# A change to a kernel

A Trainium2 kernel in raw Bass. Each change is traced through the code before it is run; then its result is given, and at the end why.

## The inputs

From the reference program:

~~~python
kernel_name = 'mk_gnn_preln_d4_gnn_r16_e0aee0'
~~~

The reference program's inputs, by name, type and shape:

~~~text
x: float32 [6250, 16]
src: int32 [206250]
dst: int32 [206250]
edge_attr_16: float32 [206250, 16]
edge_attr_6: float32 [206250, 6]
L0_gnn_W_gcn: float32 [16, 48]
L0_gnn_W1: float32 [48, 32]
L0_gnn_b1: float32 [32]
L0_gnn_W2: float32 [32, 16]
L0_gnn_b2: float32 [16]
L1_gnn_W1: float32 [6, 64]
L1_gnn_b1: float32 [64]
L1_gnn_W2: float32 [64, 256]
L1_gnn_b2: float32 [256]
L1_gnn_bias: float32 [16]
L1_gnn_gamma: float32 [16]
L1_gnn_beta: float32 [16]
L2_gnn_W1: float32 [64, 32]
L2_gnn_b1: float32 [64]
L2_gnn_W2: float32 [16, 64]
L2_gnn_b2: float32 [16]
L3_gnn_W_msg: float32 [16, 256]
L3_gnn_b_msg: float32 [256]
L3_gnn_W_attn: float32 [16, 256]
L3_gnn_b_attn: float32 [256]
~~~

## The kernel

This version passes the check below. Parts that the changes do not touch are left out, as marked.

~~~python
from contextlib import ExitStack
import concourse.bass as bass
from concourse import mybir
from concourse.alu_op_type import AluOpType as ALU
F32 = mybir.dt.float32
BF16 = mybir.dt.bfloat16
F16 = mybir.dt.float16
I32 = mybir.dt.int32
ACT = mybir.ActivationFunctionType
AX = mybir.AxisListType
P = 128
N = 6250
C = -(-N // P)
NP = C * P
E = 206250
L = -(-E // P)
D = 16
J = 26
NB = L // J
QB = 4
LQ = 440
NQ = P * LQ
NBQ = LQ // QB
EQ = P * L // 4
RW = 32
# ... lines 26 to 28 left out
T2 = 18
# ... lines 30 to 35 left out
NBLK = 8
GW = 4
NPIECE = 3
GP = 3
JP = J - GP * GW
# ... lines 41 to 45 left out
    def do(self, ins):
        ins.then_inc(self.sem, 1)
        self.n += 1
        return self.n
    def wait(self, n):
        self.eng.wait_ge(self.sem, self.base + n)
    def sync(self):
        self.eng.wait_ge(self.sem, self.base + self.n)
    def to(self, ins):
        self.do(ins)
        self.sync()
# ... lines 57 to 64 left out
def gnn_kernel(nc, a, out):
    ctx = ExitStack()
    def sb(name, shape, dt=F32, c=ctx):
        return c.enter_context(nc.sbuf_tensor(name, shape, dt))
# ... lines 69 to 74 left out
    tab = [dram(f"tab{k}", ((NP, NP, NP, 2 * NP)[k], (D, 2 * D, T2, 2 * D)[k])) for k in range(4)]
# ... lines 76 to 85 left out
    with ctx:
        ident = sb("ident", [P, P])
# ... lines 88 to 95 left out
        same = sb("same", [P, L])
# ... lines 97 to 100 left out
        edges_of = sb("edges_of", [P, LQ], I32)
        void = sb("void", [P, LQ, 4])
        void_src = sb("void_src", [P, LQ, 4], I32)
# ... lines 104 to 107 left out
        src_lo = sb("src_lo", [P, L])
        src_hi = sb("src_hi", [P, L])
# ... lines 110 to 119 left out
        through = sb("through", [P, P])
# ... lines 121 to 123 left out
        srci = sb("srci", [P, L], I32)
# ... lines 125 to 165 left out
        class At:
            def __init__(self, k, i=None):
                self.k, self.i, self.b = k, i, k % 2
            def of(self, per, more):
                return self.k * per + more if self.i is None else self.i * (2 * per) + (self.k * per + more)
            def half(self, per, more):
                return self.k // 2 * per + more if self.i is None else self.i * per + (self.k // 2 * per + more)
            def cols(self, size=J, more=0):
                return bass.ds(self.of(size, more), size)
            def plus(self, d):
                return At(self.k + d, self.i)
        def walk(e, n, step, ch=None, per=0, head=0, tail=2):
            for k in range(head):
                step(At(k))
            with e.Fori(0, (n - head - tail) // 2) as i:
                if ch:
                    ch.loop(i, 2 * per)
                step(At(head, i))
                step(At(head + 1, i))
            if ch:
                ch.end((n - head - tail) // 2)
            for k in range(n - tail, n):
                step(At(k))
# ... lines 189 to 191 left out
        c, sbl, psl, seml = stage("prep")
# ... lines 193 to 474 left out
        def turn_wait(e, s, value):
            e.wait_ge(s, value)
            e.sem_inc(s_turns, 1)
        def indices(idx, b):
            return bass.IndirectOffsetOnAxis(ap=idx[:, b:b + 1], axis=0)
# ... lines 480 to 529 left out
        c, sbl, psl, seml = stage("gcn")
# ... lines 531 to 605 left out
                    def ahead(at, g):
                        mask(at, g)
                        nxt, g = (at, g + 2) if g + 2 < GP else (at.plus(1), g + 2 - GP)
                        if nxt.k < NB:
                            chosen(nxt, g)
# ... lines 611 to 714 left out
        c, sbl, psl, seml = stage("gcn_nodes")
        with c:
            G = 7
# ... lines 718 to 789 left out
        c, sbl, psl, seml = stage("nnconv")
# ... lines 791 to 795 left out
        JN = J - GN * GW
        NG = -(-J // 4)
        with c:
# ... lines 799 to 823 left out
            with nc.Block() as block:
# ... lines 825 to 865 left out
                def _(e):
                    def gather(at):
# ... lines 868 to 871 left out
                        for j in range(JN):
                            e.indirect_dma_start(out=got[at.b][:, j, :], out_offset=None, in_=tab[1],
                                                 in_offset=indices(idx[at.b], j)).then_inc(s_got[at.b], 16)
                    walk(e, NB, gather, head=2)
                @block.tensor
                def _(e):
# ... lines 878 to 888 left out
                    def matrices(at, g):
                        rounds = -(-min(2 * g + 2, JJ) * P // WT)
                        turn_wait(e, s_relu, at.of(2 * QT, 2 * rounds + 2))
                        turn_wait(e, s_msg, at.of(NG, g + 1))
                        to = pw[(at.b * NG + g) % 2]
                        for j in range(2 * g, min(2 * g + 2, JJ)):
                            mm = [e.matmul(to[:, t * 512 + (j - 2 * g) * 256:t * 512 + (j - 2 * g + 1) * 256],
                                           tT[at.b][t * H1:(t + 1) * H1, j * P:(j + 1) * P], W2[t * H1:(t + 1) * H1, :],
                                           start=True, stop=True) for t in range(2)]
                        for t in range(2):
                            mm[t].then_inc(s_edge[t], 1)
                    def summed(at, g):
# ... lines 901 to 903 left out
                        for n in range(NC):
                            for part in range(NPIECE):
                                mm = e.matmul(pacc[:, :],
# ... lines 907 to 910 left out
                    def picked(at, g):
# ... lines 912 to 914 left out
                        for j in range(GW):
                            at_col = q * GW * 2 * D + j * 2 * D
                            mm = e.matmul(psel[:, at_col:at_col + 2 * D], held[q][:, j * P:(j + 1) * P], pick2[:, :],
                                          start=True, stop=True)
                        mm.then_inc(s_sel, 1)
                    def step(at):
                        nxt = at.plus(1)
# ... lines 922 to 942 left out
                def _(e):
# ... lines 944 to 958 left out
                    def step(at):
# ... lines 960 to 974 left out
                def _(e):
# ... lines 976 to 999 left out
                    def ahead(at, g):
                        mask(at, g)
                        if at.k < NB - 1:
                            chosen(at.plus(1), g)
# ... lines 1004 to 1020 left out
                    def step(at):
# ... lines 1022 to 1044 left out
        c, sbl, psl, seml = stage("bn")
# ... lines 1046 to 1091 left out
        c, sbl, psl, seml = stage("quads")
        with c:
# ... lines 1094 to 1116 left out
            with nc.Block() as block:
# ... lines 1118 to 1131 left out
                def _(e):
# ... lines 1133 to 1136 left out
                    for q in range(C):
                        e.indirect_dma_start(out=quad_rows, out_offset=indices(first_quad, q), in_=row[:, q, :],
                                             in_offset=None, bounds_check=NQ - 1, oob_is_err=False).then_inc(s_put, 16)
                @block.tensor
                def _(e):
# ... lines 1142 to 1148 left out
                    e.transpose(pc[:, 0:3], shifted[:, :], ident[0:3, 0:3]).then_inc(s_back, 1)
# ... lines 1150 to 1244 left out
        c, sbl, psl, seml = stage("sheaf")
        H2 = 64
        JH = J // 2
        NR = 4
        PAIR = 64
        HH = NHI // 2
        QS = LQ // NB
        QR = LQ - NB * QS
        with c:
            line_at = [sbl(f"line_at{b}", [P, QS], I32) for b in range(2)]
            line = [sbl(f"line{b}", [P, QS, 4, RW]) for b in range(2)]
            rest_at = sbl("rest_at", [P, QR], I32)
            rest = sbl("rest", [P, QR, 4, RW])
# ... lines 1258 to 1262 left out
            idx = [sbl(f"idx{b}", [P, J], I32) for b in range(2)]
# ... lines 1264 to 1268 left out
            got = [sbl(f"got{b}", [P, J, PAIR]) for b in range(2)]
# ... lines 1270 to 1283 left out
            run = [sbl(f"run{b}", [P, J, D]) for b in range(2)]
            from_src = sbl("from_src", [P, C, D])
            banks = ExitStack()
            lows = [sb(f"sheaf_lows{q}", [P, JH, P], BF16, banks) for q in range(2)]
            hot_lo = sb("sheaf_hot_lo", [P, JH, P], BF16, banks)
            wide = [[sb(f"sheaf_wide{b}{q}", [P, NPIECE, JH, P], BF16, banks) for q in range(2)] for b in range(2)]
            hot_hi = [sb(f"sheaf_hot_hi{q}", [P, NHI], BF16, banks) for q in range(NR)]
            pg, pv, pacc = ([ps(f"sheaf_{n}{q}", [P, 512], banks) for q in range(2)] for n in ("g", "v", "acc"))
# ... lines 1292 to 1299 stand in the diff
            line_rows = quad_lines.rearrange("(p l) f -> p l f", p=P)
            s_begun, s_got_l, s_got_r, s_st, s_kept = (seml(f"{n}0", f"{n}1") for n in ("begun", "got_l", "got_r", "st", "kept"))
            s_got = (s_got_l, s_got_r)
# ... lines 1303 to 1306 left out
            JA = 2 * parts[0][1]
            with nc.Block() as block:
                @block.sync
                def _(e):
# ... lines 1311 to 1320 left out
                    e.dma_start(b2.rearrange("k (n f) -> k n f", f=D),
                                a["L2_gnn_b2"][:, None, :].to_broadcast([1, 2 * JH, D])).then_inc(s_w, 16)
                    def load_begun(at):
                        e.dma_start(begun[at.b][:, :, :], start_rows[:, at.cols(), :]).then_inc(s_begun[at.b], 16)
                    def put_lines(at):
# ... lines 1326 to 1333 stand in the diff
                            turn_wait(e, s_begT, at.of(1, 4))
                            load_begun(at.plus(5))
# ... lines 1336 to 1341 left out
                    for part in range(NPIECE):
                        e.dma_start(b2_rows[part:part + 1, :], b2_parts[:, part, :]).then_inc(s_w, 16)
                    for b in range(3):
                        e.wait_ge(s_begT, b + 1)
                        load_begun(At(b + 2))
# ... lines 1347 to 1353 stand in the diff
                @block.gpsimd
# ... lines 1355 to 1397 stand in the diff
                    e.sem_inc(s_acc, NR)
                    def turned(at, g):
                        q = (at.b * NG + g) % 2
                        turn_wait(e, s_gTc, at.of(NG, g + 1))
                        e.transpose(pg[q][:, 0:P], got[at.b][:, 2 * g:2 * g + 2, :].rearrange("p t f -> p (t f)"),
                                    ident[:, :]).then_inc(s_gT, 1)
# ... lines 1404 to 1411 left out
                    def vectors(at, g):
                        q = (at.b * NG + g) % 2
                        turn_wait(e, s_zc, at.of(NG, g + 3))
                        for j in range(2):
# ... lines 1416 to 1420 left out
                            mm = e.matmul(pv[half][:, col * 2 * D:(col + 1) * 2 * D],
                                          zT[q][:, j * P:(j + 1) * P], W2[:, :],
                                          start=False, stop=False, skip_group_check=True)
                        mm.then_inc(s_used, 1)
                    def phase(at, part, sums=()):
                        groups = range(*parts[part])
                        steps, sums = len(groups) + 2, list(sums)
                        if part == 0:
                            turn_wait(e, s_held, at.of(1, 1))
                        n = 16 * (JA, J - JA)[part]
                        turn_wait(e, s_got[part][at.b], at.half(n, n))
# ... lines 1432 to 1437 left out
                    def add(at, j):
                        half, col = divmod(j, JH)
                        if col == 0:
                            turn_wait(e, s_wide, at.of(2, half + 1))
                        turn_wait(e, s_hot, at.of(J, j + 1))
                        for part in range(NPIECE):
                            for k in range(2):
                                mm = e.matmul(pacc[k][:, 0:HH], wide[at.b][half][:, part, col, :],
                                              hot_hi[(at.b * J + j) % NR][:, k * HH:(k + 1) * HH],
                                              start=False, stop=False, skip_group_check=True)
                        mm.then_inc(s_acc, 1)
                    def step(at):
# ... lines 1450 to 1464 left out
                def _(e):
# ... lines 1466 to 1468 left out
                    def low_digits(at, half):
                        if at.k > 0:
                            e.wait_ge(s_lo, at.of(2, half - 1))
                        e.copy(lows[half][:, :, :],
                               src_lo[:, bass.ds(at.of(J, half * JH), JH)][:, :, None].to_broadcast([P, JH, P])).then_inc(s_lows, 1)
# ... lines 1474 to 1498 left out
                    def begins(at):
                        e.wait_ge(s_begun[at.b], at.half(16, 16))
                        if at.k > 0:
                            e.wait_ge(s_scan, at.of(1, 0))
                            e.copy(begunT[at.b][:, :, 0], heldT[1 - at.b][:, :, J]).then_inc(s_begT_part, 1)
                        e.copy(same_h[:, :, 1:], same[:, None, at.cols()].to_broadcast([P, T2, J])).then_inc(s_begT_part, 1)
                        e.copy(begunT[at.b][:, :, 1:], begun[at.b].rearrange("p j f -> p f j")).then_inc(s_begT, 1)
                    def held(at):
                        e.wait_ge(s_scan, at.of(1, 1))
                        e.copy(got[at.b][:, :, T2:2 * T2], heldT[at.b][:, :, 1:].rearrange("p f j -> p j f")).then_inc(s_held, 1)
                    def runs_of(at):
                        if at.k > 0:
                            e.wait_ge(s_run, at.of(1, 0))
                        e.copy(same_r[:, :, 1:], same[:, None, at.cols()].to_broadcast([P, D, J])).then_inc(s_same, 1)
                    def put_out(at):
                        e.wait_ge(s_run, at.of(1, 1))
                        e.wait_ge(s_kept[at.b], at.half(1, 1))
                        e.copy(run[at.b][:, :, :], runT[at.b][:, :, 1:].rearrange("p f j -> p j f")).then_inc(s_out, 1)
                    def step(at):
# ... lines 1518 to 1537 left out
                def _(e):
# ... lines 1539 to 1551 left out
                    for c0 in range(0, L, NHI):
                        cols = slice(c0, min(c0 + NHI, L))
                        digit = number_i[:, 0:cols.stop - c0]
                        ch.to(e.tensor_scalar(digit, srci[:, cols], NLO - 1, None, ALU.bitwise_and))
# ... lines 1556 to 1563 stand in the diff
                        if part < NPIECE - 1:
                            ch.to(e.tensor_tensor(b2[:, :], b2[:, :], b2_parts[:, part, :], ALU.subtract))
                    e.sem_inc(s_parts, 1)
                    two = [P, JH, 2, D]
                    def rows(t):
                        return t.rearrange("p f j -> p (f j)")
                    def hold(at):
                        e.wait_ge(s_begT, at.of(1, 1))
                        e.wait_ge(s_begT_part, at.of(2, 1))
                        if at.k >= 2:
                            e.wait_ge(s_held, at.of(1, -1))
                        ch.do(e.tensor_tensor_scan(rows(heldT[at.b]), rows(same_h), rows(begunT[at.b]), 0.0, ALU.mult, ALU.add))
                        ch.tell(s_scan)
                    def sums(at):
                        e.wait_ge(s_same, at.of(1, 1))
                        if at.k >= 2:
                            e.wait_ge(s_out, at.of(1, -1))
# ... lines 1581 to 1637 left out
                    def half_step(at, half, chosen=True):
                        nxt = at.plus(1)
                        cols = list(range(half * JH, (half + 1) * JH)) if chosen else []
                        if at.k < NB - 1:
                            n = 16 * (JA, J - JA)[half]
                            e.wait_ge(s_got[half][nxt.b], nxt.half(n, n))
                            if cols:
                                choose(at, cols.pop(0))
# ... lines 1646 to 1651 stand in the diff
                                for make in level:
                                    n = ch.do(make())
                                if cols and k % 4 != 3:
                                    choose(at, cols.pop(0))
                                ch.wait(n)
                                if k == n_msg - 1:
                                    e.sem_inc(s_vfree, 1)
                                    if half == 1:
                                        e.sem_inc(s_msg, 1)
                                if k == n_msg:
                                    e.sem_inc(s_lo, 1)
                            e.sem_inc(s_wide, 1)
# ... lines 1664 to 1669 stand in the diff
                        if at.k < NB - 3:
                            hold(at.plus(3))
                    for b in range(2):
                        hold(At(b))
# ... lines 1674 to 1680 stand in the diff
            n7 = NHI // 7
            turn = prod.rearrange("p j t f -> p (j t f)")[:, 0:NHI]
            back = line[0].rearrange("p q n f -> p (q n f)")[0:n7, :].rearrange("p (t n) -> p t n", t=7)
            with nc.Block() as block:
# ... lines 1685 to 1695 left out
                def _(e):
                    e.wait_ge(s_u, 2)
                    for t in range(7):
                        mm = e.transpose(pg[t // 4][0:n7, t % 4 * P:(t % 4 + 1) * P], turn[:, t * n7:(t + 1) * n7], ident[:, :])
                    mm.then_inc(s_t, 1)
# ... lines 1701 to 1709 left out
            s_n, = seml("n")
# ... lines 1711 to 1721 left out
        c, sbl, psl, seml = stage("attn")
        CH = D * D
        E4 = 4 * QB
# ... lines 1725 to 1747 stand in the diff
                @block.sync
                def _(e):
                    e.wait_ge(s_one, 1)
                    for r0 in range(0, P, RW):
                        for t, n in ((Wc[r0:r0 + D, 0:CH], a["L3_gnn_W_attn"]), (Wc[r0:r0 + D, CH:], a["L3_gnn_W_msg"]),
                                     (Wc[r0 + D:r0 + D + 1, 0:CH], a["L3_gnn_b_attn"]),
# ... lines 1754 to 1756 left out
                    def load(at):
                        e.dma_start(line[at.b].rearrange("p q n f -> p q (n f)"), line_rows[:, at.cols(QB), :]).then_inc(s_line[at.b], 16)
                    def load_next(at):
                        turn_wait(e, s_got[at.b], at.half(16 * E4, 16 * E4))
                        turn_wait(e, s_turn, at.of(1, 1))
                        load(at.plus(2))
                    for k in range(2):
# ... lines 1764 to 1776 stand in the diff
                    def sources(at):
                        turn_wait(e, s_line[at.b], at.half(16, 16))
                        if at.k >= 2:
                            turn_wait(e, s_t, at.of(2 * QB, 2 - 2 * QB))
                        ids = line[at.b].bitcast(I32)
                        for q in range(QB):
                            for n in range(4):
                                e.indirect_dma_start(out=got[at.b][:, 4 * q + n, :], out_offset=None, in_=tab[3],
                                                     in_offset=indices(ids[:, q, n, :], D + 2)).then_inc(s_got[at.b], 16)
                    walk(e, NBQ, sources, head=2)
# ... lines 1787 to 1793 stand in the diff
                        for q in range(QB):
                            mm = e.transpose(pturn[:, q * P:(q + 1) * P], line[at.b][:, q, :, :].rearrange("p n f -> p (n f)"),
                                             ident[:, :])
                        mm.then_inc(s_turn, 1)
                    def matrices(at, q, half):
                        if q + half == 0:
                            turn_wait(e, s_ef, at.of(1, 2))
                        turn_wait(e, s_t, at.of(2 * QB, 2 * q + half + 1))
                        for n in range(2):
                            r0 = (2 * half + n) * RW
                            e.matmul(pw[half][:, n * 512:(n + 1) * 512], efT[at.b][r0:r0 + RW, q, :], Wc[r0:r0 + RW, :],
                                     start=True, stop=True).then_inc(s_col[n], 1)
                    def quad_sum(at, q):
# ... lines 1807 to 1823 stand in the diff
                            matrices(At(0), q, half)
                    turned(At(1))
                    walk(e, NBQ, step, head=2)
                    for q in range(QB):
                        quad_sum(At(NBQ - 1), q)
                @block.scalar
                def _(e):
                    e.sem_inc(s_ef, 1)
                    e.sem_inc(s_x, 3)
                    def features(at):
                        e.wait_ge(s_turn, at.of(1, 1))
                        e.copy(efT[at.b].rearrange("p q n -> p (q n)"), pturn[:, :]).then_inc(s_ef, 1)
# ... lines 1836 to 1843 stand in the diff
                            features(at.plus(2))
                    features(At(0))
                    features(At(1))
                    walk(e, NBQ, step)
                @block.vector
                def _(e):
                    ch = Chain(e, s_v)
                    ch.do(e.memset(Wc[:, :], 0.0))
                    ch.do(e.memset(off[:, 0:CH], -BIG))
                    ch.do(e.memset(off[:, CH:], 0.0))
                    ch.do(e.memset(S[1][:, QB - 1, 0:CH], -BIG))
                    ch.do(e.memset(S[1][:, QB - 1, CH:], 0.0))
                    ch.tell(s_one)
                    e.sem_inc(s_t, 2)
                    e.sem_inc(s_taken, 2)
                    def times(at, q, half):
# ... lines 1860 to 1867 stand in the diff
                                        pw[half].rearrange("p (i o) -> p i o", o=D),
                                        got[at.b][:, 2 * n:2 * n + 2, :].rearrange("p n f -> p (n f)")[:, :, None].to_broadcast(
                                            [P, 4 * D, D]),
# ... lines 1871 to 1877 stand in the diff
                            scalar=same_q[:, bass.ds(at.of(QB, q), 1)], in1=pq[q % 2][:, :],
                            op0=ALU.mult, op1=ALU.add).then_inc(s_taken, 1)
                    def a_block(at):
                        Sb, Tb, So = S[at.b], T[at.b], S[1 - at.b]
                        prev, nxt = at.plus(-1), at.plus(1)
                        more, before = at.k < NBQ - 1, at.k > 0
                        def forward(q):
                            return ch.do(e.scalar_tensor_tensor(
                                out=Sb[:, q, 0:CH], in0=So[:, QB - 1, 0:CH] if q == 0 else Sb[:, q - 1, 0:CH],
                                scalar=apart_q[:, bass.ds(at.of(QB, q), 1)], in1=Sb[:, q, 0:CH], op0=ALU.add, op1=ALU.max))
# ... lines 1888 to 1891 left out
                        def ahead(*which):
                            for q, half in which:
                                if more:
                                    times(nxt, q, half)
                        def add(q):
# ... lines 1897 to 1924 stand in the diff
                            ch.do(e.tensor_tensor(to, to, Sb[:, half, None, 0:CH].to_broadcast([P, QB // 2, 4, CH]), ALU.subtract))
                            ch.tell(s_sub)
                        ch.to(e.tensor_tensor(drop[:, :], So[:, QB - 1, 0:CH], Sb[:, 0, 0:CH], ALU.subtract))
# ... lines 1928 to 1940 stand in the diff
                                              So[:, QB - 1, CH:].rearrange("p (t c) -> p t c", t=2),
                                              scale[:, None, :].to_broadcast([P, 2, CH]), ALU.mult))
                        ch.sync()
                    for q in range(QB):
                        for half in range(2):
                            times(At(0), q, half)
                    walk(e, NBQ, a_block, ch, 2 + QB + QB - 1 + 2 + 2 + 1, head=2)
                    for q in range(QB):
                        sums(At(NBQ - 1), q)
                    e.wait_ge(s_taken, NBQ * QB + 2)
                    e.sem_inc(s_state, 1)
            banks.close()
# ... lines 1953 to 1963 left out
            G = 7
# ... lines 1965 to 1968 left out
            s_u, s_pt, s_d, s_ex, s_sh, s_pb, s_own, s_mrg, s_put, s_at0, s_at1, s_done, s_more = seml(
                "u", "pt", "d", "ex", "sh", "pb", "own", "mrg", "put", "at0", "at1", "done", "more")
            s_at = (s_at0, s_at1)
            def of_inputs(t):
                return t.rearrange("p g (i o) -> p g o i", i=D)
            with nc.Block() as block:
                @block.tensor
                def _(e):
                    for k in range(6):
                        e.transpose((pT, pB)[k // 4][:, k % 4 * P:(k % 4 + 1) * P],
                                    last_state[:, k * P:(k + 1) * P], ident[:, :]).then_inc(s_pt, 1)
                    e.wait_ge(s_sh, 1)
                    for k in range(6):
                        e.transpose((pC, pD)[k // 4][:, k % 4 * P:(k % 4 + 1) * P], sh[:, k, :], ident[:, :]).then_inc(s_pb, 1)
                @block.gpsimd
                def _(e):
                    e.indirect_dma_start(out=own[:, :], out_offset=None, in_=states,
                                         in_offset=indices(own_quad, 0)).then_inc(s_own, 16)
                    for k in range(C // G):
                        if k >= 2:
                            e.wait_ge(s_done, k - 1)
                        for g in range(G):
                            e.indirect_dma_start(out=st[k % 2][:, g, :], out_offset=None, in_=states,
                                                 in_offset=indices(last_quad, k * G + g)).then_inc(s_at[k % 2], 16)
                        if k == 1:
                            e.wait_ge(s_mrg, 1)
                            e.indirect_dma_start(out=merged, out_offset=indices(carry_q, 0), in_=row[:, :],
                                                 in_offset=None, bounds_check=NP - 1, oob_is_err=False).then_inc(s_put, 16)
# ... lines 1997 to 2002 left out
                def _(e):
                    e.wait_ge(s_d, 1)
                    e.activation(ea[:, :, :], ea[:, :, :], ACT.Exp).then_inc(s_ex, 1)
                    e.activation(eb[:, :, :], eb[:, :, :], ACT.Exp).then_inc(s_ex, 1)
                    e.wait_ge(s_d, 2)
                    e.activation(e1[:, :], e1[:, :], ACT.Exp).then_inc(s_ex, 1)
                    e.activation(e2[:, :], e2[:, :], ACT.Exp).then_inc(s_ex, 1)
                @block.vector
                def _(e):
# ... lines 2012 to 2058 left out
                    for k in range(C // G):
                        e.wait_ge(s_at[k % 2], 16 * G * (k // 2 + 1))
# ... lines 2061 to 2072 left out
        c, sbl, psl, seml = stage("store")
        s_out, = seml("out")
        with nc.Block() as block:
            @block.sync
            def _(e):
                e.dma_start(out, x[:, :, :]).then_inc(s_out, 16)
                e.wait_ge(s_out, 16)
# ... lines 2080 to 2083 left out
def kernel(**inputs):
# ... lines 2085 to 2087 left out
    got = {k: np.asarray(v) for k, v in inputs.items()}
# ... lines 2089 to 2121 left out
~~~

## The check

Each version is built for the chip and then run in the instruction-level simulator with its race detector on. The run must end, and the outputs must be finite and agree with the reference within bounds. A version can fail by a data race, a semaphore race, a deadlock, NaN or inf, wrong values, a read of memory that it has not written, or a refusal by the build. The simulator fills memory that was never written with NaN and refuses most reads of bytes that still belong to an earlier tile.

## Change 1, to the kernel above

~~~diff
--- before.py
+++ after.py
@@ -1292,8 +1292,8 @@
             pz = ps("sheaf_z", [P, 1024], banks)
             s_v, s_w, s_one, s_pool, s_parts, s_gT, s_gTc, s_zc, s_used, s_vc, s_vfree, s_hot, s_acc, s_wide, s_lows = seml(
                 "v", "w", "one", "pool", "parts", "gT", "gTc", "zc", "used", "vc", "vfree", "hot", "acc", "wide", "lows")
-            s_lo, s_msg, s_idx, s_held, s_scan, s_begT, s_begT_part, s_run, s_same, s_out = seml(
-                "lo", "msg", "idx", "held", "scan", "begT", "begT_part", "run", "same", "out")
+            s_lo, s_msg, s_held, s_scan, s_begT, s_begT_part, s_run, s_same, s_out = seml(
+                "lo", "msg", "held", "scan", "begT", "begT_part", "run", "same", "out")
             s_z = seml("z_even", "z_odd")
             s_at, s_rest, s_mk = seml("line_at", "rest", "mk")
             s_ln, s_lst = (seml(f"{n}0", f"{n}1") for n in ("ln", "lst"))
@@ -1326,8 +1326,7 @@
                         turn_wait(e, s_mk, at.of(2, 4))
                         e.dma_start(line_rows[:, at.cols(QS), :], line[at.b].rearrange("p q n f -> p q (n f)")).then_inc(s_lst[at.b], 16)
                     def step(at):
-                        if at.k > 0:
-                            put_lines(at.plus(-1))
+                        put_lines(at)
                         e.wait_ge(s_out, at.of(1, 1))
                         e.dma_start(run_rows[:, at.cols(), :], run[at.b][:, :, :]).then_inc(s_st[at.b], 16)
                         if at.k < NB - 5:
@@ -1347,7 +1346,6 @@
                     e.wait_ge(s_mk, 2)
                     e.dma_start(line_rows[:, NB * QS:, :], rest.rearrange("p q n f -> p q (n f)")).then_inc(s_w, 16)
                     walk(e, NB, step, head=2, tail=6)
-                    put_lines(At(NB - 1))
                     for b in range(2):
                         e.wait_ge(s_lst[b], 16 * (NB // 2))
                     e.wait_ge(s_w, 16 * (15 + NPIECE + 1))
@@ -1355,43 +1353,26 @@
                 def _(e):
                     e.iota(number_i[:, :], pattern=[[1, NHI]], base=0, channel_multiplier=0).then_inc(s_pool, 1)
                     e.wait_ge(s_one, 1)
-                    def fix(t, cols):
-                        e.tensor_copy(t[:, :, :, D + 1], void[:, cols, :]).then_inc(s_mk, 1)
-                        ids = t.bitcast(I32)[:, :, :, D + 2]
-                        e.tensor_tensor(ids, ids, void_src[:, cols, :], ALU.add).then_inc(s_mk, 1)
+                    def sources(at):
+                        if at.k >= 2:
+                            turn_wait(e, s_msg, at.of(1, -1))
+                        for j in range(J):
+                            e.indirect_dma_start(out=got[at.b][:, j, 0:T2], out_offset=None, in_=tab[2],
+                                                 in_offset=indices(idx[at.b], j)).then_inc(s_got[int(j >= JA)][at.b], 16)
                     def lines(at):
                         if at.k >= 2:
+                            turn_wait(e, s_at, at.of(1, -1))
                             turn_wait(e, s_lst[at.b], at.half(16, 0))
-                        e.tensor_copy(line_at[at.b][:, :], edges_of[:, at.cols(QS)]).then_inc(s_at, 1)
-                        turn_wait(e, s_at, at.of(1, 2))
                         for q in range(QS):
                             e.indirect_dma_start(out=line[at.b][:, q, :, :].rearrange("p n f -> p (n f)"), out_offset=None,
                                                  in_=a["lines"], in_offset=indices(line_at[at.b], q)).then_inc(s_ln[at.b], 16)
-                    def fixed(at):
-                        turn_wait(e, s_ln[at.b], at.half(16 * QS, 16 * QS))
-                        fix(line[at.b], at.cols(QS))
                     def step(at):
                         sources(at)
                         lines(at)
-                        if at.k > 0:
-                            fixed(at.plus(-1))
-                    def sources(at):
-                        if at.k >= 2:
-                            turn_wait(e, s_msg, at.of(1, -1))
-                        e.tensor_copy(idx[at.b][:, :], srci[:, at.cols()]).then_inc(s_idx, 1)
-                        turn_wait(e, s_idx, at.of(1, 1))
-                        for j in range(J):
-                            e.indirect_dma_start(out=got[at.b][:, j, 0:T2], out_offset=None, in_=tab[2],
-                                                 in_offset=indices(idx[at.b], j)).then_inc(s_got[int(j >= JA)][at.b], 16)
-                    e.tensor_copy(rest_at[:, :], edges_of[:, NB * QS:]).then_inc(s_at, 1)
-                    e.wait_ge(s_at, 1)
                     for q in range(QR):
                         e.indirect_dma_start(out=rest[:, q, :, :].rearrange("p n f -> p (n f)"), out_offset=None,
                                              in_=a["lines"], in_offset=indices(rest_at, q)).then_inc(s_rest, 16)
-                    e.wait_ge(s_rest, 16 * QR)
-                    fix(rest, slice(NB * QS, LQ))
                     walk(e, NB, step, head=2)
-                    fixed(At(NB - 1))
                 @block.tensor
                 def _(e):
                     e.wait_ge(s_w, 16 * (15 + NPIECE))
@@ -1556,8 +1537,23 @@
                         ch.to(e.tensor_copy(src_lo[:, cols], digit))
                         ch.to(e.tensor_scalar(digit, srci[:, cols], NLO.bit_length() - 1, None, ALU.arith_shift_right))
                         ch.to(e.tensor_copy(src_hi[:, cols], digit))
+                    for b in range(2):
+                        ch.do(e.tensor_copy(idx[b][:, :], srci[:, b * J:(b + 1) * J]))
+                        ch.do(e.tensor_copy(line_at[b][:, :], edges_of[:, b * QS:(b + 1) * QS]))
+                    ch.to(e.tensor_copy(rest_at[:, :], edges_of[:, NB * QS:]))
                     e.sem_inc(s_one, 1)
                     e.sem_inc(s_vfree, 2)
+                    def fix(t, cols):
+                        e.tensor_copy(t[:, :, :, D + 1], void[:, cols, :]).then_inc(s_mk, 1)
+                        ids = t.bitcast(I32)[:, :, :, D + 2]
+                        e.tensor_tensor(ids, ids, void_src[:, cols, :], ALU.add).then_inc(s_mk, 1)
+                    def fixed(at):
+                        e.wait_ge(s_ln[at.b], at.half(16 * QS, 16 * QS))
+                        fix(line[at.b], at.cols(QS))
+                        if at.k < NB - 2:
+                            e.tensor_copy(line_at[at.b][:, :], edges_of[:, at.plus(2).cols(QS)]).then_inc(s_at, 1)
+                    e.wait_ge(s_rest, 16 * QR)
+                    fix(rest, slice(NB * QS, LQ))
                     e.wait_ge(s_w, 16 * 15)
                     for part in range(NPIECE):
                         ch.to(e.tensor_copy(b2_parts[:, part, :], b2[:, :]))
@@ -1646,6 +1642,8 @@
                             e.wait_ge(s_vc, nxt.of(2, half + 3))
                             levels = messages(nxt, half)
                             n_msg = len(levels)
+                            if half == 1 and nxt.k < NB - 2:
+                                levels[0].append(lambda: e.tensor_copy(idx[nxt.b][:, :], srci[:, nxt.plus(2).cols()]))
                             for k, level in enumerate(levels + widened(nxt, half)):
                                 if k == n_msg + 4 and nxt.k >= 2:
                                     e.wait_ge(s_acc, at.of(J, (half + 1) * JH - J + NR))
@@ -1664,6 +1662,7 @@
                         for j in cols:
                             choose(at, j)
                     def step(at):
+                        fixed(at)
                         half_step(at, 0)
                         sums(at)
                         half_step(at, 1)
@@ -1674,7 +1673,7 @@
                     for half in range(2):
                         half_step(At(-1), half, chosen=False)
                     hold(At(2))
-                    walk(e, NB, step, ch, 2 * 28 + 3, head=2, tail=4)
+                    walk(e, NB, step, ch, 2 * 28 + 4, head=2, tail=4)
                     e.wait_ge(s_acc, NB * J + NR)
                     e.wait_ge(s_out, NB)
             s_u, s_t, s_sent, s_from = seml("u", "t", "sent", "from")
@@ -1725,23 +1724,22 @@
         with c:
             banks = ExitStack()
             S = [sbl(f"S{b}", [P, QB, S3]) for b in range(2)]
-            Wc = sb("attn_Wc", [P, 2 * CH], c=banks)
-            off = sb("attn_off", [1, 2 * CH], c=banks)
+            carried, scale, drop = (src_lo[:, c0:c1] for c0, c1 in ((0, 2 * CH), (2 * CH, 3 * CH), (3 * CH, 4 * CH)))
+            off = src_lo[0:1, 4 * CH:6 * CH]
+            Wc = src_hi[:, 0:2 * CH]
+            efT = [src_hi[:, (b + 1) * QB * P:(b + 2) * QB * P].rearrange("p (q n) -> p q n", n=P) for b in range(2)]
             line = [sb(f"attn_line{b}", [P, QB, 4, RW], c=banks) for b in range(2)]
             got = [sb(f"attn_got{b}", [P, E4, 2 * D], c=banks) for b in range(2)]
-            efT = [sb(f"attn_efT{b}", [P, QB, P], c=banks) for b in range(2)]
             T = [sb(f"attn_T{b}", [P, QB, 4, 2 * CH], c=banks) for b in range(2)]
+            X = sb("attn_X", [P, QB, 4, 2 * CH], c=banks)
             two = sb("attn_two", [P, QB, 2, CH], c=banks)
-            drop = sb("attn_drop", [P, CH], c=banks)
-            scale = sb("attn_scale", [P, CH], c=banks)
-            carried = sb("attn_carried", [P, 2 * CH], c=banks)
             pw = [ps(f"attn_w{q}", [P, 1024], banks) for q in range(2)]
             pq = [ps(f"attn_q{q}", [P, 512], banks) for q in range(2)]
             pturn = ps("attn_turn", [P, 512], banks)
             s_w, s_v, s_one, s_turn, s_ef, s_t, s_prod, s_quad, s_taken, s_sub, s_e, s_x, s_state = seml(
                 "w", "v", "one", "turn", "ef", "t", "prod", "quad", "taken", "sub", "e", "x", "state")
             s_col = seml("col_even", "col_odd")
-            s_line, s_got, s_sc = (seml(f"{n}0", f"{n}1") for n in ("line", "got", "sc"))
+            s_line, s_got, s_tops, s_sc = (seml(f"{n}0", f"{n}1") for n in ("line", "got", "tops", "sc"))
             state_rows = states.rearrange("(p l) f -> p l f", p=P)
             halves = (slice(0, QB // 2), slice(QB // 2, QB))
             with nc.Block() as block:
@@ -1764,13 +1762,20 @@
                         load(At(k))
                     for k in range(2):
                         load_next(At(k))
+                    def keep_tops(at):
+                        turn_wait(e, s_sub, at.of(2, 1))
+                        e.dma_start(state_rows[:, at.cols(QB), 0:CH], S[at.b][:, :, 0:CH]).then_inc(s_tops[at.b], 16)
                     def keep(at):
                         if at.k < NBQ - 4:
                             load_next(at.plus(2))
+                        if at.k < NBQ - 1:
+                            keep_tops(at.plus(1))
                         turn_wait(e, s_state, at.of(1, 1))
-                        e.dma_start(state_rows[:, at.cols(QB), :], S[at.b][:, :, :]).then_inc(s_sc[at.b], 16)
+                        e.dma_start(state_rows[:, at.cols(QB), CH:], S[at.b][:, :, CH:]).then_inc(s_sc[at.b], 16)
+                    keep_tops(At(0))
                     walk(e, NBQ, keep, tail=4)
                     for b in range(2):
+                        e.wait_ge(s_tops[b], 16 * (NBQ // 2))
                         e.wait_ge(s_sc[b], 16 * (NBQ // 2))
                 @block.gpsimd
                 def _(e):
@@ -1787,7 +1792,6 @@
                 @block.tensor
                 def _(e):
                     e.wait_ge(s_w, 16 * 5 * (P // RW))
-                    e.sem_inc(s_quad, 2 * QB)
                     def turned(at):
                         turn_wait(e, s_line[at.b], at.half(16, 16))
                         turn_wait(e, s_ef, at.of(1, 1))
@@ -1807,17 +1811,24 @@
                         turn_wait(e, s_prod, at.of(2, q // 2 + 1))
                         turn_wait(e, s_taken, at.of(QB, q + 1))
                         for n in range(4):
-                            mm = e.matmul(pq[q % 2][:, :], ident[:, :], T[at.b][:, q, n, :], start=n == 0, stop=n == 3)
+                            mm = e.matmul(pq[q % 2][:, :], ident[:, :], X[:, q, n, :], start=n == 0, stop=n == 3)
                         mm.then_inc(s_quad, 1)
+                    def quad_matrices(at, q):
+                        if at.k < NBQ:
+                            for half in range(2):
+                                matrices(at, q, half)
+                    def quad_sums(at, half):
+                        if at.k >= 0:
+                            for q in range(QB // 2):
+                                quad_sum(at, QB // 2 * half + q)
                     def step(at):
-                        for q in range(QB):
-                            if at.k > 0:
-                                quad_sum(at.plus(-1), q)
-                            if at.k < NBQ - 1:
-                                for half in range(2):
-                                    matrices(at.plus(1), q, half)
+                        quad_matrices(at.plus(1), 0)
+                        quad_sums(at.plus(-1), 0)
+                        for q in range(1, QB):
+                            quad_matrices(at.plus(1), q)
                         if at.k < NBQ - 2:
                             turned(at.plus(2))
+                        quad_sums(at.plus(-1), 1)
                     turned(At(0))
                     for q in range(QB):
                         for half in range(2):
@@ -1836,8 +1847,9 @@
                     def step(at):
                         for n, half in enumerate(halves):
                             e.wait_ge(s_sub, at.of(2, n + 1))
-                            to = T[at.b][:, half, :, 0:CH]
-                            e.activation(to, to, ACT.Exp).then_inc(s_x, 1)
+                            if at.k > 0:
+                                e.wait_ge(s_quad, at.of(QB, QB // 2 * (n + 1) - QB))
+                            e.activation(X[:, half, :, 0:CH], T[at.b][:, half, :, 0:CH], ACT.Exp).then_inc(s_x, 1)
                         e.wait_ge(s_e, at.of(1, 1))
                         e.activation(scale[:, :], drop[:, :], ACT.Exp).then_inc(s_x, 1)
                         if at.k < NBQ - 2:
@@ -1860,8 +1872,8 @@
                         n = 2 * q + half
                         if n == 0:
                             e.wait_ge(s_got[at.b], at.half(16 * E4, 16 * E4))
-                        if half == 0:
-                            e.wait_ge(s_quad, at.of(QB, q + 1))
+                            if at.k >= 2:
+                                e.wait_ge(s_prod, at.of(2, -2))
                         for t in range(2):
                             e.wait_ge(s_col[t], at.of(2 * QB, n + 1))
                         e.tensor_tensor(T[at.b][:, q, 2 * half:2 * half + 2, :].rearrange("p n (i o) -> p (n i) o", o=D),
@@ -1871,7 +1883,9 @@
                                         ALU.mult).then_inc(s_t, 1)
                     def sums(at, q):
                         Sb = S[at.b]
-                        e.wait_ge(s_quad, at.of(QB, q + 1 + 2 * QB))
+                        if q == 0 and at.k >= 2:
+                            e.wait_ge(s_sc[at.b], at.half(16, 0))
+                        e.wait_ge(s_quad, at.of(QB, q + 1))
                         e.wait_ge(s_taken, at.of(QB, q + 2))
                         e.scalar_tensor_tensor(
                             out=Sb[:, q, CH:], in0=carried[:, :] if q == 0 else Sb[:, q - 1, CH:],
@@ -1897,28 +1911,22 @@
                             if before:
                                 sums(prev, q)
                         e.wait_ge(s_t, at.of(2 * QB, 2 * QB + 2))
+                        ch.to(e.tensor_tensor(two[:, :, :, :], Tb[:, :, 0:2, 0:CH], Tb[:, :, 2:4, 0:CH], ALU.max))
                         if at.k >= 2:
-                            e.wait_ge(s_sc[at.b], at.half(16, 0))
-                        ch.to(e.tensor_tensor(two[:, :, :, :], Tb[:, :, 0:2, 0:CH], Tb[:, :, 2:4, 0:CH], ALU.max))
+                            e.wait_ge(s_tops[at.b], at.half(16, 0))
                         ch.to(e.tensor_tensor(Sb[:, :, 0:CH], two[:, :, 0, :], two[:, :, 1, :], ALU.max))
-                        for q in range(2):
+                        for q, cols in enumerate((((0, 0), (0, 1)), ((1, 0), (1, 1)), ((2, 0),), ((2, 1),))):
                             n = forward(q)
-                            ahead((q, 0), (q, 1))
-                            add(q)
+                            ahead(*cols)
                             ch.wait(n)
-                        n = forward(2)
-                        ahead((2, 0))
-                        ch.wait(n)
-                        n = forward(3)
-                        ahead((2, 1))
-                        ch.wait(n)
                         n = back(2)
-                        add(2)
+                        add(0)
                         ch.wait(n)
                         n = back(1)
                         ahead((3, 0))
                         ch.wait(n)
                         back(0)
+                        add(1)
                         ch.sync()
                         for half in halves:
                             to = Tb[:, half, :, 0:CH]
@@ -1928,13 +1936,14 @@
                         ch.do(e.tensor_scalar(drop[:, :], drop[:, :], 0.0, None, ALU.min))
                         ch.tell(s_e)
                         ahead((3, 1))
+                        add(2)
                         add(3)
                         if before:
                             e.wait_ge(s_taken, at.of(QB, 2))
                             e.sem_inc(s_state, 1)
                         for n, half in enumerate(halves):
                             e.wait_ge(s_x, at.of(3, 3 + n + 1))
-                            e.tensor_tensor(Tb[:, half, :, CH:], Tb[:, half, :, CH:], Tb[:, half, :, 0:CH],
+                            e.tensor_tensor(X[:, half, :, CH:], Tb[:, half, :, CH:], X[:, half, :, 0:CH],
                                             ALU.mult).then_inc(s_prod, 1)
                         e.wait_ge(s_x, at.of(3, 6))
                         ch.do(e.tensor_tensor(carried[:, :].rearrange("p (t c) -> p t c", t=2),
~~~

### Trace

1. Hunks, in order.
- Sheaf semaphores: `s_idx` is dropped.
- Sheaf sync: `put_lines(at)` runs in step k instead of k+1, and its trailing call is gone.
- Sheaf gpsimd: the copies to `idx`, `line_at`, `rest_at` and `fix` are gone; `lines` waits on `s_at`.
- Sheaf vector: those copies and `fix`/`fixed` arrive; the chain count per step goes from 59 to 60.
- Attn buffers: `carried`, `scale`, `drop`, `off`, `Wc`, `efT` become slices of `src_lo`/`src_hi`; a single `X` is new; `s_tops` is new.
- Attn sync: tops and sums of `S` are stored apart.
- Attn tensor: the `s_quad` preset is gone, `quad_sum` reads `X`, and the order within a step changes.
- Attn scalar: exp writes `X` behind a new `s_quad` wait.
- Attn vector: new waits in `times`, `sums`, `a_block`; products go to `X`; `ahead`/`add` are reordered.

2. Sizes: L = 1612, NB = 62, QS = 7, QR = 6, NBQ = 110, CH = 256. In `src_lo` the slices are 0:512, 512:768, 768:1024 and 1024:1536 on row 0. In `src_hi`, `Wc` takes 0:512 and `efT` 512:1024 and 1024:1536. All end below 1612, are disjoint, and are fp32. `Wc`, `off` and `S[1]` still get their memsets. `drop` and `scale` are written before use. `X` adds 32 KiB and about 12 KiB leaves; the total cannot be formed, since many allocations are left out.

3. First contents of `idx`, `line_at`, `rest_at`: vector writes them, `ch.to` waits for the chain, then `e.sem_inc(s_one, 1)`. Gpsimd waits for `s_one` before its first gather. Closed.

4. Reuse of `line_at`: `fixed(k)` waits `s_ln[b]` at 112·(k//2+1), all seven gathers, then overwrites with k+2 and raises `s_at` to k+1. `lines(k+2)` waits for k+1. For k = 2 the wait is 1, given by `fixed(0)`; for k = 61 it is 60, given by `fixed(59)`. The increments on `s_ln[b]` for k+2 can start only after that wait is past. Ordered both ways.

5. Reuse of `idx`: at half 1 both `s_got` halves of nxt have been waited for, so every gather has read its index. The copy joins `levels[0]`, is chained, and precedes `s_msg` = nxt+1, which `sources(nxt+2)` awaits. One copy per step matches 59 → 60. In the loop real nxt is at most 58, below 60, so a single code shape is right.

6. Could the sheaf block? `fixed(k)` needs `lines(k)`, behind `sources(k)` (`s_msg` ≥ k-1) and `s_lst` from `put_lines(k-2)`. All come from earlier steps. `s_rest` needs only `s_one`, raised before it. `s_mk` reaches 2k+4 at `fixed(k)`, as `put_lines(k)` asks. The int32 add moves to VectorE, exact for these ids; the ids index tables of NP = 6272 rows. No block, no rounding.

7. Attn `s_quad` without its preset: `sums(k,q)` waits 4k+q+1, the count after that quad sum. `quad_sum` waits `s_taken` 4k+q+1, meaning the sum two before has left the bank. Consistent. Tensor step k issues `matrices(k+1,0)`, which needs all of `times(k)`, then sums of k-1. Matrices 1..3 of k+1 need times up to (2,1), all issued before `add(0)`. `quad_sums(k-1,1)` needs sums 0 and 1, which are issued before the subtraction. No cycle appears.

8. `X` has one buffer. Is exp of block k held back until the quad sums of k-1 have read it? The guard is `if at.k > 0: e.wait_ge(s_quad, at.of(QB, QB // 2 * (n + 1) - QB))`. The value is right: 4(k-1)+2, then 4(k-1)+4. But `at.k` is a Python number, and scalar runs `walk(e, NBQ, step)` with head 0. The Fori body is built once, with `At(0, i)` and `At(1, i)`. For `At(0, i)` the condition is false, so every even block in the loop, 2, 4, ..., 106, emits no wait at all.

9. Does something else order it? At block 2, half 0: exp waits `s_sub` ≥ 5. Before that subtraction vector issued `add(0)` and `add(1)`, whose sums waited for `s_quad` 5 and 6. Half 0 of `X` is thus free. Half 1: exp waits only `s_sub` ≥ 6. The sums waiting for `s_quad` 7 and 8 are `add(2)` and `add(3)`, placed after both subtractions. Tensor issues `quad_sums(1, 1)` last in its step 2, after matrices of block 3 and `turned(4)`. Its matmuls read `X[:, 2:4, ...]` while ScalarE may write `X[:, 2:4, :, 0:CH]`. The features path gives no order either: scalar's wait for the turn concerns `turned`, which is issued before those matmuls. Nothing orders the pair.

10. The same question for the other new guards. In `sums`, `if q == 0 and at.k >= 2` gets `prev`. Vector walks with head 2, so the body has prev = `At(1, i)` and `At(2, i)`. For `At(1, i)` the wait on `s_sc[1]` is not emitted, so blocks 3, 5, ..., 105 write `S[1][:, 0, CH:]` without waiting for the store of block k-2. The old wait stood in `a_block`, where `at.k` was 2 or 3. The `s_tops` waits cover other DMAs: tops(k-1) is issued before the sums store of k-2. The Trainium skill's DMA page says that only a completion semaphore orders such transfers. A second unordered pair.

11. `times` guards with nxt, k = 3 or 4 in the body, so `s_prod` is emitted; `s_tops` in `a_block` uses k = 2 or 3 and is emitted. `keep` has only upper bounds, true throughout its loop. `keep_tops(k)` waits `s_sub` 2k+1, after the tops are final; its columns are disjoint from the sums store. Those hold.

12. Weighing: the sheaf part looks sound. In attn two WAR hazards come from build-time conditions inside a rolled loop: `X` half 1 on even blocks, met first at block 2, and `S[1]` sums on odd blocks from 3. Both lack an ordering edge on any schedule, so the race detector should report the first. Wrong values would come later, if at all. The forecast is a data race.

Verdict before the run: it fails with a data race (chance of passing: 4 in 100).

### Result

The version failed with a data race.

~~~text
RaceCondition: Single-core race (core 0)
WRITE(attn_X) without proper synchronization with prior op READ(attn_X) which is PE instruction #27180, but this WRITE is only synchronized with PE instructions through #27173.
Prior Instruction I-13460 :  PE Matmult out=[dt.float32@attn_q0_set:[[512, 128], [1, 512]]] in=[dt.float32@attn_X_set+4096:[[8192, 128], [1, 512]], dt.float32@ident_set:[[128, 128], [1, 128]]] start_tensor_calc=True stop_tensor_calc=False tile_size=(128, 128) tile_position=(0, 0) 
Current Instruction I-13732 : ACT Activation wait:S[attn_sub]>=R[Activation_tmp_13729] out=[dt.float32@attn_X_set+4096:[[8192, 128], [512, 8], [1, 256]]] in=[dt.float32@attn_T0_set+4096:[[8192, 128], [512, 8], [1, 256]], 0, 1, 0] func=ActivationFunctionType.Exp  update:S[attn_x]++1
~~~

## Trying a fix

Step 8 found it, and step 9 showed that nothing else orders half 1. Offset `attn_X_set+4096` is 2·4·512, quad 2; PE read #27180 into `attn_q0` belongs to that quad sum, while the Exp is ordered only through #27173. Its `attn_sub` wait supplies no s_quad edge. Step 10's S guard needs mending too.

~~~diff
--- before.py
+++ after.py
@@ -1857,5 +1857,5 @@
                     features(At(0))
                     features(At(1))
-                    walk(e, NBQ, step)
+                    walk(e, NBQ, step, head=2)
                 @block.vector
                 def _(e):
@@ -1954,5 +1954,5 @@
                         for half in range(2):
                             times(At(0), q, half)
-                    walk(e, NBQ, a_block, ch, 2 + QB + QB - 1 + 2 + 2 + 1, head=2)
+                    walk(e, NBQ, a_block, ch, 2 + QB + QB - 1 + 2 + 2 + 1, head=4)
                     for q in range(QB):
                         sums(At(NBQ - 1), q)
~~~

Scalar's body is now built from blocks 2 and 3, so both emit the `s_quad` wait. Vector's is built from 4 and 5; `prev` is 3 and 4, so both emit `s_sc`. The remaining 106 and 104 blocks are even, and each still has 14 chained operations. Quad sums 2 and 3 need only `add(0)` and `add(1)`, issued before the subtractions, so no cycle appears. A fault the first race hid, or left-out chain code, remains the risk. Chance of passing: 85 in 100.

The patched version passed the check.

The pass covers both `walk` edits together; no run tested either one alone, and the patched version was not run on a chip. The patch cures: even blocks' exp now waits for the earlier quad sums, an overlap that was never safe.

"supplies no s_quad edge" is too strong: `s_sub` carries the order of quads 0 and 1 through `add(0)` and `add(1)`. "need only" is false: `quad_sum` also waits for `s_prod`.

## Why change 1 failed

The deciding rule comes from the code: a Python condition is fixed when the loop body is built. Before the change, exp worked in place on `T[at.b]`, two buffers whose reuse waited on `s_quad` in `times`.

The Trainium skill's overview ("The Big Picture") says engines run in parallel and synchronize only through semaphores, so a chip can also overwrite `X` before TensorE reads it. Whether values change there is not run.

The trace in hindsight. Steps 8 and 9 decided it. The message shows an even block.

Step 6 is false in "the ids index tables of NP = 6272 rows": the stored ids gather from `tab[3]`, which has 2 * NP = 12544 rows. The values in `void_src` are left out.

Step 10's second fault follows from the code, but no run showed it: the first race ended the failing run, and the patched version already emits the `s_sc` wait. The space doubt of step 2 is settled for the build, as the run reached the race detector.

To carry over. When a reuse wait sits under a Python test such as `if at.k > 0`, check the `k` that the rolled loop body is built with, including shifted forms such as `at.plus(-1)`. If a block run by the loop needs the wait and no other wait orders that reuse, the test must be true there; a longer head is one way to make it so.
